# A change to a kernel

A Trainium2 kernel in raw Bass. Each change is traced through the code before it is run; then its result is given, and at the end why.

## The inputs

From the reference program:

~~~python
kernel_name = 'mk_seq_preln_d1_jaxref_r8_4bca52'
_drawn_inputs = setup_inputs
def setup_inputs(seed: int=0):
    np.random.seed(seed)
    _w = jnp.asarray
    def _L0_attn_setup():
        import jax, jax.numpy as jnp
        import numpy as np
        ROPE_BASE = 10000.0
        def _rope_tables(T, head_dim, dtype):
            inv_freq = 1.0 / ROPE_BASE ** (jnp.arange(0, head_dim, 2, dtype=jnp.float32) / head_dim)
            freqs = jnp.arange(T, dtype=jnp.float32)[:, None] * inv_freq[None, :]
            freqs = jnp.repeat(freqs, 2, axis=-1)
            return (jnp.cos(freqs).astype(dtype), jnp.sin(freqs).astype(dtype))
        def _rotate_half(x):
            x = x.reshape(x.shape[:-1] + (-1, 2))
            x1, x2 = (x[..., 0], x[..., 1])
            return jnp.stack((-x2, x1), axis=-1).reshape(x.shape[:-2] + (-1,))
        def _apply_rope(x, cos, sin):
            return x * cos[None, None] + _rotate_half(x) * sin[None, None]
        key = jax.random.key(seed)
        k1, k2, k3 = jax.random.split(key, 3)
        B, T, C = (4, 256, 128)
        x = jax.random.normal(k1, (B, T, C), dtype=jnp.float32)
        W_attn = jax.random.normal(k2, (C, 3 * C), dtype=jnp.float32) * 0.02
        W_proj = jax.random.normal(k3, (C, C), dtype=jnp.float32) * 0.02
        return {'x': x, 'W_attn': W_attn, 'W_proj': W_proj}
    _L0_attn_in = _L0_attn_setup()
    def _L0_ffn_setup():
        import jax, jax.numpy as jnp
        import numpy as np
        from jax.scipy.special import logsumexp
        EPS = 1e-06
        SINKHORN_ITERS = 8
        TEMPERATURE = 1.0
        def sinkhorn(logits):
            t = jnp.log(jnp.clip(logits, EPS)) / TEMPERATURE
            for _ in range(SINKHORN_ITERS):
                t = t - logsumexp(t, axis=-2, keepdims=True)
                t = t - logsumexp(t, axis=-1, keepdims=True)
            return jnp.exp(t)
        key = jax.random.key(seed)
        k1, k2, k3 = jax.random.split(key, 3)
        b, n, d, e, h = (4, 512, 128, 8, 1)
        x = jax.random.normal(k1, (b, n, d), dtype=jnp.float32)
        gate_w = jax.random.normal(k2, (h, d, e), dtype=jnp.float32)
        experts = jax.random.normal(k3, (e, d, d), dtype=jnp.float32) * 0.02
        return {'x': x, 'gate_w': gate_w, 'experts': experts}
    _L0_ffn_in = _L0_ffn_setup()
    _d = {'L0_attn_x': _L0_attn_in['x'], 'L0_attn_W_attn': _L0_attn_in['W_attn'], 'L0_attn_W_proj': _L0_attn_in['W_proj'], 'L0_ffn_gate_w': _L0_ffn_in['gate_w'], 'L0_ffn_experts': _L0_ffn_in['experts']}
    _x0 = _d['L0_attn_x']
    _d['L0_attn_x'] = jax.random.normal(jax.random.fold_in(jax.random.key(seed), 1), (8, 512, 128), dtype=_x0.dtype)
    del _x0
    return _d
def setup_inputs(seed=0):
    import zlib
    import numpy as np
    out = dict(_drawn_inputs(seed))
    spreads = {}
    factors = {'L0_attn_W_attn': 5.65, 'L0_attn_W_proj': 3.685}
    for name, (base, spread) in spreads.items():
        noise = np.random.default_rng([zlib.crc32(name.encode()), seed]).standard_normal(out[name].shape)
        drawn = base * np.exp(spread * noise) if base else spread * noise
        out[name] = jnp.asarray(drawn.astype(out[name].dtype))
    for name, factor in factors.items():
        out[name] = (out[name] * factor).astype(out[name].dtype)
    return out
~~~

## The kernel

This version passes the check below. Parts that the changes do not touch are left out, as marked.

~~~python
import numpy as np
import concourse.bass as bass
from concourse import mybir
from contextlib import ExitStack
F32 = mybir.dt.float32
F16 = mybir.dt.float16
BF16 = mybir.dt.bfloat16
U32 = mybir.dt.uint32
ACT = mybir.ActivationFunctionType
ALU = mybir.AluOpType
AX = mybir.AxisListType
B, T, C = 8, 512, 128
H, HD = 16, 8
E = 8
P = 128
TB = T // P
PAIRS = H // 2
# ... lines 18 to 24 left out
SLOTS = [[slice(0, 3), slice(3, 5), slice(5, 6)], [slice(1, 6, 2), slice(0, 5, 4), slice(2, 3)]]
PRODUCTS = len(Q_PART)
HEAD_ROWS = len(Q_PART) * HD
# ... lines 28 to 30 left out
EARLY = 1
VS = HD + 1
VKB = VS + H * 2 * VS + 32
STEP = [("w", 8), ("n", 0), ("n", 1), ("v", 0), ("u", 0), ("w", 9), ("x", 0), ("u", 1), ("u", 2),
        ("mx", 0), ("v", 3), ("u", 3), ("v", 1), ("v", 2), ("u", 4), ("c", 0), ("x", 1), ("u", 5),
        ("c", 1), ("u", 6), ("c", 2), ("x", 2), ("u", 7), ("c", 3), ("c", 4), ("c", 5), ("x", 3),
        ("ot", 0), ("c", 6), ("u", 8), ("c", 7), ("u", 9), ("x", 4)]
LAST_V = [i for kind, i in STEP if kind == "v"][-1]
EXTRAS = {(0, 1): ("k", 1), (1, 1): ("yT", -1), (1, 2): ("proj", -1), (1, 3): ("v", 1),
          (2, 1): ("xnT", 2), (2, 2): ("q", 2), (3, 2): ("xn2T", -1), (3, 3): ("logits", -1)}
TURN = [i ^ 16 for i in range(32)]
PRODUCT = {(2, "c", 5): (0, 2), (0, "c", 2): (1, 1)}
ROTATE = {(2, "c", 7): (0, 2), (0, "c", 4): (1, 1)}
CUT = {(3, "v", 1): (0, 0, 2), (3, "c", 4): (0, 1, 2), (0, "c", 1): (0, 2, 1),
       (1, "x", 0): (1, 0, 1), (1, "v", 1): (1, 1, 1), (1, "c", 1): (1, 2, 1)}
SUBTRACT = {(3, "c", 1): (0, 0, 2), (3, "c", 5): (0, 1, 2), (1, "u", 2): (1, 0, 1), (1, "u", 3): (1, 1, 1)}
# ... lines 47 to 54 stand in the diff
def planned(steps, done=()):
    def of(b):
        return {at: v[:-1] + (b + v[-1],) for at, v in steps.items() if 0 <= b + v[-1] < B and not (b == 0 and at in done)}
    return [of(b) for b in range(B)]
EXTRAS_OF = planned(EXTRAS, FIRST_K)
PRODUCT_OF = planned(PRODUCT, FIRST_K)
ROTATE_OF = planned(ROTATE, FIRST_K)
CUT_OF = planned(CUT)
SUBTRACT_OF = planned(SUBTRACT)
NORMALIZE_OF = planned(NORMALIZE)
UNITS = [[(3, i, 0)] for i in range(4)] + [[(2, i, 0), (0, i, 3 * P)] for i in range(4)] + \
        [[(1, 2 * i, 0), (1, 2 * i + 1, 2 * P)] for i in range(2)]
NU = len(UNITS)
# ... lines 68 to 75 left out
def _shared_bank_users():
    users = [("xnT", 0), ("xnT", 1)]
# ... lines 78 to 88 left out
BANK_TURN = _shared_bank_users()
# ... lines 90 to 92 left out
GATHER_BATCHES = -(-GATHERED // TB)
SINK = [(0, 6), (6, B)]
SINK_EARLY = 6
SUMS_AT = {(3, "v", LAST_V): 0, (3, "x", 3): 1}
ROWS_AT = T + 2 * B * E - 2 + E
# ... lines 98 to 104 left out
class Batch:
    def __init__(self, b):
        self.b, self.par, self.prev, self.nxt = b, b % 2, b > 0, b < B - 1
def build(nc, x_in, w_qkv, w_swap, w_proj, gate_w, experts, rope, tri, ident, small, out):
    ctx = ExitStack()
    with ctx:
        def sb(name, shape, dt=F32):
            return ctx.enter_context(nc.sbuf_tensor(name, shape, dt))
        def sem(name):
            return ctx.enter_context(nc.semaphore(name))
# ... lines 115 to 125 left out
        KZ = [[arena([P, PAIRS, T], BF16) for h in range(2)] for i in range(2)]
        QP = [arena([P, PAIRS, T], BF16) for i in range(2)]
# ... lines 128 to 134 left out
        ROPE = sb("ROPE", [P, 4, T])
# ... lines 136 to 138 left out
        SMALL = sb("SMALL", [P, ROWS_AT + TB * GATHER_BATCHES * E])
        RANKC = sb("RANKC", [P, 2 * B * E - 2], BF16)
        ONES = sb("ONES", [P, P])
        NHALF = sb("NHALF", [P, B * TB])
        ONER = sb("ONER", [2, PAIRS // 2, T], BF16)
        X = sb("X", [P, B * TB, C])
        LG = sb("LG", [P, B * TB, E])
        VP = [sb(f"VP{i}", [P, TB * VKB]) for i in range(2)]
        XN = sb("XN", [P, TB, C])
        XNT = sb("XNT", [P, T])
        ST = sb("ST", [P, B * TB, 6])
        MV = sb("MV", [P, B * TB, 2])
        RSTD = sb("RSTD", [P, B * TB])
# ... lines 152 to 169 left out
        PROD = [sb(f"PROD{h}", [P, TB, (hi - lo) * E]) for h, (lo, hi) in enumerate(SINK)]
# ... lines 171 to 178 left out
        TOPI = sb("TOPI", [B * E, TOPK], U32)
        TOPF = sb("TOPF", [B * E, 2, TOPK])
        IT = sb("IT", [P, B * E // 2])
        TOKEN = sb("TOKEN", [P, T], F16)
# ... lines 183 to 192 left out
        IDX = sb("IDX", [P, TB, GATHER_BATCHES], U32)
# ... lines 194 to 200 left out
        MB = ctx.enter_context(nc.psum_tensor("MB", [P, T], F32))
        MBH = MB[:, :].bitcast(BF16)
        MB4 = MB[:, :].rearrange("p (a c) -> p a c", a=TB)
        SUMS = (ROWP[2], MB)
        FIRSTB = ROWP + CH[0:2]
        EXPB = [CHB[:, 0:2 * T], ROWB[:, 0:2 * T]]
        DIRECTB = [(CH[0], CH[1]), (ROWP[0], ROWP[1]), (CH[2], PVB[:, :])]
        BITP = ROWP[2][:, 0:3 * B * TB].rearrange("p (k n) -> p k n", k=3)
        y_dram = nc.dram_tensor("expert_outputs", [1 + GATHERED * P * E, C], F32, kind="Internal").ap()
        xn2_dram = nc.dram_tensor("xn2_scratch", [B, P, T], F32, kind="Internal").ap()
        scratch = nc.dram_tensor("parts_scratch", [2, 2, PRODUCTS, HD, 2, PAIRS, T], BF16, kind="Internal").ap()
        ident_loaded = sem("ident_loaded")
        x_first = sem("x_first_loaded")
# ... lines 214 to 219 stand in the diff
        built = sem("constants_built")
        first_turned = sem("first_turned")
        one_rows = sem("one_rows_loaded")
        rows_ready = sem("score_rows_ready")
        row_max = sem("row_max_done")
        nmax_high = sem("minus_max_high")
        nmax_ready = sem("minus_max_ready")
        chunk_ready = sem("score_chunk_ready")
        exp_done = sem("exp_done")
        causal_done = sem("causal_done")
        pv_done = sem("pv_done")
        pv_copied = sem("pv_copied")
        misc_full = sem("misc_full")
        misc_free = sem("misc_free")
        ln_stats = sem("ln_stats")
        ln_rstd = sem("ln_rstd")
        xn_ready = sem("xn_ready")
# ... lines 237 to 239 left out
        resid = [sem("q_residual"), sem("k_residual")]
        part = [sem("q_part"), sem("k_part")]
        xn2_saved = sem("xn2_saved")
        stored = [sem("q_stored"), sem("k_stored")]
# ... lines 244 to 273 left out
        def store_part(queue, b, par, w, n):
            queue.wait_ge(part[w], 3 * b + n + 1)
            dst = scratch[w, par][SLOTS[w][n]].rearrange("s d h a t -> (d h a) s t")
            queue.dma_start(dst, PARTS[w][:, n:n + 1, :].to_broadcast([P, dst.shape[1], T])).then_inc(stored[w], 16)
        def load_rows(queue, b, par, w):
            queue.wait_ge(stored[w], 48 * b + 48)
            for h in range(2):
                rows = (QP[par] if w == 0 else KZ[par][h])[:, :, :].rearrange("p a t -> p (a t)")
                queue.dma_start(rows[HEAD_ROWS * h:HEAD_ROWS * h + HEAD_ROWS, :],
                                scratch[w, par, :, :, h].rearrange("s d a t -> (s d) (a t)")).then_inc(loaded[w], 16)
        def first_rows(queue, w, lo, hi):
            for h in range(2):
                rows = (QP[0] if w == 0 else KZ[0][h])[HEAD_ROWS * h:HEAD_ROWS * h + HEAD_ROWS, lo:hi, :]
                queue.dma_start(rows, scratch[w, 0, :, :, h, lo:hi, :].rearrange("s d a t -> (s d) a t")
                                ).then_inc((first_loaded if lo == 0 else loaded)[w], 16)
        @block.sync
        def _(sp):
            xv = x_in.rearrange("b (t p) c -> b p t c", p=P)
            Xv = [X[:, TB * b:TB * b + TB, :] for b in range(B)]
            sp.dma_start(Xv[0], xv[0]).then_inc(x_first, 16)
# ... lines 294 to 306 stand in the diff
            sp.wait_ge(stored[0], 48)
# ... lines 308 to 315 stand in the diff
                        sp.dma_start(KZ[i][h][r:r + 2, j:PAIRS:2, :], ONER[:, :, :]).then_inc(one_rows, 16)
            def one(bt):
                if bt.nxt:
                    for w, n in PART_ORDER:
                        store_part(sp, bt.b + 1, 1 - bt.par, w, n)
                    if bt.prev:
                        sp.wait_ge(chunk_ready, 4 * NC * bt.b)
                    load_rows(sp, bt.b + 1, 1 - bt.par, 0)
                    load_rows(sp, bt.b + 1, 1 - bt.par, 1)
                if bt.prev:
                    save_xn2(bt.b - 1)
            def save_xn2(b):
                sp.wait_ge(misc_free, BANK_TURN["xn2T", b] + 1)
                sp.dma_start(xn2_dram[bass.ds(b, 1), :, :].rearrange("a p t -> p (a t)"),
                             XN2S[:, :]).then_inc(xn2_saved, 16)
            batches(sp, one)
            def load_xn2(b):
                sp.dma_start(XS[b % 2][:, :], xn2_dram[b]).then_inc(xs_ready[b % 2], 16)
            sp.wait_ge(xn2_saved, 16 * (B - 1))
            load_xn2(0)
            load_xn2(1)
            save_xn2(B - 1)
            sp.wait_ge(built, 9)
            sp.dma_start(y_dram[0:1, :], NOTHING[:, :]).then_inc(y_saved, 16)
            def save_outputs(n):
                sp.wait_ge(y_copied, n + 1)
                sp.dma_start(y_dram[1 + P * E * n:1 + P * E * (n + 1), :].rearrange("(p e) c -> p (e c)", e=E),
                             YS[:, C * E * n:C * E * n + C * E]).then_inc(y_saved, 16)
            for b in range(2, B):
                for n in range(TB * (b - 2), min(TB * (b - 1), GATHERED)):
                    save_outputs(n)
                sp.wait_ge(y_full, TB * (b - 1))
                if b == B - 1:
                    sp.wait_ge(xn2_saved, 16 * B)
                load_xn2(b)
            for b in range(GATHER_BATCHES):
                sp.wait_ge(gathered[b], 16 * (min(TB * (b + 1), GATHERED) - TB * b))
                if GATHERED < TB * (b + 1):
                    sp.wait_ge(chain, selected_by(b))
                sp.dma_start(out[b].rearrange("(t p) c -> p t c", p=P), X[:, TB * b:TB * b + TB, :]).then_inc(out_saved, 16)
            sp.wait_ge(out_saved, 16 * B)
        @block.tensor
        def _(pe):
            def misc(name, n):
                if BANK_TURN[name, n] > 0:
                    pe.wait_ge(misc_free, BANK_TURN[name, n])
            def score_rows(b, par, s, u):
# ... lines 363 to 372 left out
                for qb, i, col in UNITS[u]:
                    pair, keys = 2 * s + i // 2, P * (qb + 1)
                    last = pe.matmul(ROWP[BANK[u]][:, col:col + keys], QP[par][0:ROWS_K, pair, P * qb:keys],
                                     KZ[par][i % 2][0:ROWS_K, pair, 0:keys], start=True, stop=True)
                last.then_inc(rows_ready, 1)
            def chunk(b, par, s, c):
                n = 4 * NC * b + NC * s + c
                if c == 0:
                    pe.wait_ge(misc_free, BANK_TURN["mx", 4 * b + s] + 1)
                if not isinstance(b, int) or n >= BACK[c]:
                    pe.wait_ge(exp_done, n + 1 - BACK[c])
                for i, kb, col in CHUNKS[c]:
                    pair, n = 2 * s + i // 2, T - P * kb
                    last = pe.matmul(CH[BANK[c]][:, col:col + n], KZ[par][i % 2][0:ALL_K, pair, P * kb:P * kb + P],
                                     QP[par][0:ALL_K, pair, P * kb:T], start=True, stop=True)
                last.then_inc(chunk_ready, 1)
            def values(b, par, s, kb):
# ... lines 390 to 392 left out
                for i in range(4):
                    c, col = AT[i, kb]
                    v = VKB * kb + VS * (1 - s % 2) + 2 * VS * (4 * s + i)
                    last = pe.matmul(PVB[32 * i:32 * i + 32, P * kb:T], VP[par][:, v:v + 32],
# ... lines 397 to 404 left out
            def out_transposed(b, s):
                misc("ot", 4 * b + s)
                pe.wait_ge(pv_copied, 2 * b + s // 2 + 1)
                transposes(lambda t: OT[:, P * t:P * t + P]).then_inc(misc_full, 1)
            def max_rows(b, s):
# ... lines 410 to 414 left out
                last.then_inc(misc_full, 1)
            def xn_transposed(b):
                misc("xnT", b)
                pe.wait_ge(xn_ready, b + 1)
                transposes(lambda t: XN[:, t, :]).then_inc(misc_full, 1)
            def project(b, name, weight):
                misc(name, b)
                pe.matmul(MB[:, :], weight, XNT[:, :], start=True, stop=True).then_inc(misc_full, 1)
            def q(b): project(b, "q", WQKV[:, 0:C])
            def k(b): project(b, "k", WQKV[:, C:2 * C])
            def by_tiles(b, name, src, weight, n):
# ... lines 426 to 429 left out
                last.then_inc(misc_full, 1)
            def v(b): by_tiles(b, "v", XNT, WQKV[:, 2 * C:3 * C], C)
            def y_transposed(b):
                misc("yT", b)
                transposes(lambda t: Y[:, t, :]).then_inc(misc_full, 1)
            def proj(b): by_tiles(b, "proj", YT, WPROJ[:, :], C)
            def xn2_transposed(b):
                misc("xn2T", b)
                pe.wait_ge(xn2_ready, b + 1)
                transposes(lambda t: XN2[:, t, :]).then_inc(misc_full, 1)
            def logits(b): by_tiles(b, "logits", XN2S, WGATE[:, :], E)
            extras = {"xnT": xn_transposed, "q": q, "k": k, "v": v,
                      "yT": y_transposed, "proj": proj, "xn2T": xn2_transposed, "logits": logits}
            def warm_up(n):
# ... lines 444 to 452 stand in the diff
            for t in range(TB):
# ... lines 454 to 470 stand in the diff
            def column_sums(h, i):
                pe.wait_ge(sink_prod[h], i + 1)
                n = TB * E * (SINK[h][1] - SINK[h][0])
                pe.matmul(SUMS[h][:, 0:n], ONES[:, :], PROD[h][:, :, :].rearrange("p t c -> p (t c)"),
                          start=True, stop=True).then_inc(sink_sum[h], 1)
            def one(bt):
                b, par = bt.b, bt.par
                for s in range(4):
                    nb, npar, ns = (b, par, s + 1) if s < 3 else (b + 1, 1 - par, 0)
                    vb, vpar, vs = (b, par, s - 1) if s > 0 else (b - 1, 1 - par, 3)
                    has_next, has_values = s < 3 or bt.nxt, s > 0 or bt.prev
                    for kind, i in STEP:
# ... lines 483 to 559 left out
            for j in range(B * E // 2):
                pe.wait_ge(onehot, j + 1)
                for t in range(TB):
                    last = pe.matmul(MB[:, B * E * t + 2 * j:B * E * t + 2 * j + 2], OH[j % 8][:, P * t:P * t + P],
                                     RANKC[:, MID:MID + 2], start=True, stop=True)
# ... lines 565 to 569 left out
        def _(act):
            def take(name, n, dst, src):
                act.wait_ge(misc_full, BANK_TURN[name, n] + 1)
                act.activation(dst, src, ACT.Copy).then_inc(misc_free, 1)
            def xn_taken(b): take("xnT", b, XNT[:, :], MB[:, :])
            def v_taken(b):
                dst = VP[b % 2][:, :].rearrange("p (t v) -> p t v", t=TB)[:, :, VS:VS + 2 * H * VS]
                act.wait_ge(misc_full, BANK_TURN["v", b] + 1)
                spread_v(dst, MB4).then_inc(misc_free, 1)
            def spread_v(dst, src):
                for t in range(TB):
                    last = act.activation(dst[:, t].rearrange("p (h d) -> p h d", d=2 * VS)[:, :, 0:HD],
                                          src[:, t].rearrange("p (h d) -> p h d", d=HD), ACT.Copy)
                return last
            def normalize_x2(b, lo, hi):
                if lo == 0:
                    act.wait_ge(ln2_rstd, b + 1)
                for t in range(lo, hi):
                    last = act.activation(XN2[:, t, :], X[:, bass.ds(TB * b + t, 1), :].rearrange("p a c -> p (a c)"),
                                          ACT.Identity, scale=RSTD2[:, t:t + 1], bias=SHIFT2[:, t:t + 1])
                if hi == TB:
# ... lines 591 to 596 left out
            def cut(w, i, b):
                act.wait_ge(resid[w], 3 * b + i + 1)
                if i == 0 and not (isinstance(b, int) and b == 0):
                    act.wait_ge(stored[w], 48 * b)
# ... lines 601 to 604 left out
                    act.wait_ge(pv_done, 4 * b + s - 1)
                act.activation(PT[s % 2][:, c, :], CH[BANK[c]], ACT.Exp).then_inc(exp_done, 1)
            def max_rows_taken(b, par, s):
                take("mx", 4 * b + s, QP[par][MAX_ROW:ALL_K, 2 * s:2 * s + 2, :],
                     MBH[MAX_ROW:ALL_K, 0:T].unsqueeze(1).to_broadcast([ALL_K - MAX_ROW, 2, T]))
            def values_taken(b, s):
                act.wait_ge(pv_done, 4 * b + s + 1)
                act.activation(OT[:, :], PVB[:, :], ACT.Copy).then_inc(pv_copied, 1)
            extras = {"xnT": xn_taken, "v": v_taken, "yT": y_taken, "xn2T": xn2_taken}
            xn_taken(0)
            act.wait_ge(ident_loaded, 16)
            act.activation(IDB[:, :], IDF[:, :], ACT.Copy).then_inc(built, 1)
            for i in range(3):
# ... lines 618 to 631 stand in the diff
                for s in range(4):
                    vb, vs = (bt.b, s - 1) if s > 0 else (bt.b - 1, 3)
                    for kind, i in STEP:
                        if kind == "c":
                            exps(bt.b, s, i)
                        elif kind == "w" and (s > 0 or bt.prev):
                            exps(vb, vs, i)
                        elif kind == "mx":
                            max_rows_taken(bt.b, bt.par, s)
                        elif (kind, i) == ("v", LAST_V) and s % 2 == 0 and (s > 0 or bt.prev):
                            values_taken(vb, vs)
                        elif kind == "x" and (s, i) in EXTRAS_OF[bt.b]:
                            name, of = EXTRAS_OF[bt.b][s, i]
# ... lines 645 to 648 left out
                        if bt.prev and (s, kind, i) in NORMALIZE2:
# ... lines 650 to 664 left out
            for b in (5, 6, 4, 7):
                act.wait_ge(chain, selected_by(b))
                act.dma_start(out[b].rearrange("(t p) c -> p t c", p=P), X[:, TB * b:TB * b + TB, :]).then_inc(out_saved, 16)
        @block.gpsimd
        def _(pool):
            pool.memset(NHALF[:, :], -0.5)
            pool.memset(NOTHING[:, :], 0.0)
            pool.drain()
            pool.memset(ONES[:, :], 1.0).then_inc(built, 1)
            def rstd(n, stats, mv, dst, shift, done):
                pool.wait_ge(stats, n)
                pool.nop(nofuse=True)
                pool.tensor_scalar(dst, mv[:, :, 1], LN_EPS, None, ALU.add)
                if shift is not None:
                    pool.tensor_scalar(shift, mv[:, :, 0], -1.0, None, ALU.mult)
                pool.drain()
                last = pool.tensor_tensor(dst, dst, NHALF[:, 0:dst.shape[1]], ALU.pow)
                if shift is not None:
                    pool.drain()
                    last = pool.tensor_tensor(shift, shift, dst, ALU.mult)
                last.then_inc(done, 1)
            def normalize_x(lo, hi, b):
                if lo == 0:
                    pool.wait_ge(misc_full, BANK_TURN["xnT", b - 1] + 1)
                for t in range(lo, hi):
                    n = TB * b + t
                    last = pool.tensor_scalar(XN[:, t, :], X[:, n, :], MV[:, n, 0:1], RSTD[:, n:n + 1],
                                              ALU.subtract, ALU.mult)
                if hi == TB:
                    last.then_inc(xn_ready, 1)
            def sine_product(w, b):
                pool.wait_ge(misc_free, BANK_TURN["qk"[w], b] + 1)
                pool.nop(nofuse=True)
                pool.tensor_tensor(TS[w][:, :], TS[w][:, :], ROPE[:, 2 * w + 1, :], ALU.mult)
            def rotate(w, b):
                pool.drain()
                if not (isinstance(b, int) and b == 0):
                    pool.wait_ge(part[w], 3 * b)
                pool.tensor_tensor(RES[w][:, :], TC[w][:, :], TS[w][:, :], ALU.add).then_inc(resid[w], 1)
            def subtract(w, i, b):
                pool.wait_ge(part[w], 3 * b + i + 1)
                pool.tensor_tensor(RES[w][:, :], RES[w][:, :], PARTS[w][:, i, :], ALU.subtract).then_inc(resid[w], 1)
            def causal(b, s, z):
                c = z + 2 if z >= 2 else 2 * z + 1
                pool.wait_ge(exp_done, 4 * NC * b + NC * s + c + 1)
                pool.nop(nofuse=True)
                if z < 2:
                    v = PT[s % 2][:, c - 1:c + 1, 0:P]
                else:
                    cols = [col // P for _, _, col in CHUNKS[c]]
# ... lines 715 to 726 stand in the diff
                pool.nop(nofuse=True)
                pool.tensor_tensor(TS[w][:, :], TS[w][:, :], ROPE[:, 2 * w + 1, :], ALU.mult)
                rotate(w, 1)
            subtract(0, 0, 1)
            subtract(0, 1, 1)
            def one(bt):
                for s in range(4):
                    for kind, i in STEP:
                        vb, vs = (bt.b, s - 1) if s > 0 else (bt.b - 1, 3)
                        if kind == "c" and (i >= 4 or i % 2 == 1):
                            causal(bt.b, s, i - 2 if i >= 4 else i // 2)
                        if kind == "w" and (s > 0 or bt.prev):
                            causal(vb, vs, i - 2)
# ... lines 740 to 743 left out
                        if (s, kind, i) in SUBTRACT_OF[bt.b]:
                            subtract(*SUBTRACT_OF[bt.b][s, kind, i])
                        if (s, kind, i) in NORMALIZE_OF[bt.b]:
                            normalize_x(*NORMALIZE_OF[bt.b][s, kind, i])
                        if not bt.prev and (s, kind, i) == RSTD2_AT:
                            rstd(3 + B - 1 - PRESENT, ln_stats, MV[:, (PRESENT + 1) * TB:], RSTD[:, (PRESENT + 1) * TB:], None,
                                 ln_rstd)
                            pool.drain()
                        if bt.prev and (s, kind, i) == RSTD2_AT:
                            rstd(bt.b, ln2_stats, MV2, RSTD2[:, :], SHIFT2[:, :], ln2_rstd)
            batches(pool, one)
            causal(B - 1, 3, 6)
            causal(B - 1, 3, 7)
            rstd(B, ln2_stats, MV2, RSTD2[:, :], SHIFT2[:, :], ln2_rstd)
            pool.wait_ge(y_saved, 16 * (GATHERED + 1))
            pool.wait_ge(index_ready, 1)
            for n in range(GATHERED):
                pool.indirect_dma_start(X[:, n, :], None, y_dram[:, :],
                                        bass.IndirectOffsetOnAxis(ap=IDX[:, n % TB, n // TB:n // TB + 1], axis=0),
                                        compute_op=ALU.add).then_inc(gathered[n // TB], 16)
# ... lines 764 to 770 stand in the diff
                for t, x in enumerate(tiles):
                    dve.bn_stats(out=st[:, t, :], in_=x)
                dve.drain()
                for t in range(len(tiles)):
                    last = dve.bn_aggr(out=mv[:, t, :], in_=st[:, t, :])
                last.then_inc(done, 1)
            def turn(b, name, w):
                if b > 0:
                    dve.wait_ge(resid[w], 3 * b - 2)
                dve.wait_ge(misc_full, BANK_TURN[name, b] + 1)
                dve.tensor_tensor(TC[w][:, :], MB[:, :], ROPE[:, 2 * w, :], ALU.mult)
                dve.stream_shuffle(TS[w][:, :], MB[:, :], TURN).then_inc(misc_free, 1)
            def row_maxima(b, s, u):
# ... lines 784 to 792 left out
            def minus_max(b, s, half):
                mx = MX[s % 2][:, :].rearrange("p (a h) -> p a h", h=2)
                if half == 0:
                    dve.wait_ge(row_max, NU * (4 * b + s + 1))
                    dve.tensor_scalar(NMX[:, :, :, 0], mx, -1.0, None, ALU.mult).then_inc(nmax_high, 1)
                else:
                    dve.wait_ge(nmax_high, 4 * b + s + 1)
                    dve.scalar_tensor_tensor(out=NMX[:, :, :, 1], in0=mx, scalar=-1.0, in1=NMX[:, :, :, 0],
                                             op0=ALU.mult, op1=ALU.subtract).then_inc(nmax_ready, 1)
            def out_taken(b, s):
                o = MB[:, :].rearrange("p (t i r) -> p t i r", t=TB, i=4)
                dve.wait_ge(misc_full, BANK_TURN["ot", 4 * b + s] + 1)
                dve.reciprocal(RSUM[:, :, :, :], o[:, :, :, HD:HD + VS + 1:VS])
                dve.drain()
                for g in range(2):
                    c = 32 * (s - 1 + g)
                    y = Y[:, :, c:c + 32].rearrange("p t (i d) -> p t i d", i=4)
                    last = dve.tensor_tensor(y, o[:, :, :, VS * g:VS * g + HD],
                                             RSUM[:, :, :, g].unsqueeze(3).to_broadcast([P, TB, 4, HD]), ALU.mult)
                last.then_inc(misc_free, 1)
            def add_attention(b):
                dve.wait_ge(misc_full, BANK_TURN["proj", b] + 1)
                xt = X[:, bass.ds(4 * b, TB), :].rearrange("p t c -> p (t c)")
                dve.tensor_tensor(xt, MB[:, :], xt, ALU.add).then_inc(misc_free, 1)
            def statistics2(b):
                dve.wait_ge(misc_free, BANK_TURN["proj", b] + 1)
                dve.nop(nofuse=True)
                statistics([tile_of(b, t) for t in range(TB)], ST2, MV2, ln2_stats)
            def clip_logits(b):
                dve.wait_ge(misc_full, BANK_TURN["logits", b] + 1)
                dve.tensor_scalar(LG[:, bass.ds(4 * b, TB), :].rearrange("p t e -> p (t e)"),
# ... lines 824 to 841 stand in the diff
                if i % 2 == 1:
                    last.then_inc(first_turned, 1)
            def first_sum(w):
                dve.wait_ge(first_turned, w + 1)
                dve.tensor_tensor(RES[w][:, :], TC[w][:, :], TS[w][:, :], ALU.add).then_inc(resid[w], 1)
            def first_subtract(w, i):
                dve.wait_ge(part[w], i + 1)
                dve.tensor_tensor(RES[w][:, :], RES[w][:, :], PARTS[w][:, i, :], ALU.subtract).then_inc(resid[w], 1)
            def second_turn(w):
# ... lines 851 to 859 stand in the diff
            first_turn(2)
            first_turn(3)
            first_sum(1)
# ... lines 863 to 883 stand in the diff
                lo, hi = SINK[h]
                bs = slice(lo, hi)
                return (KT[:, bs, :, :], SCALED[:, bs, :, :],
                        PROD[h][:, :, :].rearrange("p t (b e) -> p b t e", e=E),
                        RINV[:, TB * lo:TB * hi], RSC[:, TB * lo:TB * hi], CSC[:, bs, :], CSUM[:, bs, :],
                        GATES[:, :, bs, :].rearrange("p t b e -> p b t e"))
            def rows(v, h):
                lo, hi = SINK[h]
                return v.rearrange("p (b t) -> p b t", t=TB).unsqueeze(3).to_broadcast([P, hi - lo, TB, E])
            def begin(h):
                lo, hi = SINK[h]
                lg = LG[:, TB * lo:TB * hi, :]
                kt, _, prod, rinv, rsc, _, _, _ = halves(h)
                dve.tensor_reduce(out=rsc, in_=lg, axis=AX.X, op=ALU.max)
                dve.drain()
                dve.reciprocal(rinv, rsc)
                dve.drain()
                dve.tensor_tensor(kt, lg.rearrange("p (b t) e -> p b t e", t=TB), rows(rinv, h), ALU.mult)
                dve.drain()
                dve.tensor_tensor(prod, kt, rows(rsc, h), ALU.mult).then_inc(sink_prod[h], 1)
            def rescale(i, h, steps):
                lo, hi = SINK[h]
                last = i == SINKHORN_ITERS - 1
                kt, scaled, prod, rinv, rsc, csc, csum, gates = halves(h)
                for step in steps:
                    if step == 0:
                        dve.wait_ge(sink_sum[h], i + 1)
                        blocks = SUMS[h][:, 0:TB * E * (hi - lo)].rearrange("p (t b e) -> p b e t", t=TB, e=E)
                        dve.tensor_reduce(out=csum, in_=blocks, axis=AX.X, op=ALU.add).then_inc(sink_step[h], 1)
# ... lines 913 to 915 left out
                    elif step == 2:
                        dve.wait_ge(sink_step[h], 5 * i + 2)
                        dve.tensor_tensor(scaled, kt, csc.unsqueeze(2).to_broadcast([P, hi - lo, TB, E]),
                                          ALU.mult).then_inc(sink_step[h], 1)
                    elif step == 3:
                        dve.wait_ge(sink_step[h], 5 * i + 3)
                        dve.tensor_reduce(out=rinv, in_=scaled.rearrange("p b t e -> p (b t) e"),
                                          axis=AX.X, op=ALU.add).then_inc(sink_step[h], 1)
# ... lines 924 to 926 left out
                    else:
                        dve.wait_ge(sink_step[h], 5 * i + 5)
                        dve.tensor_tensor(gates if last else prod, scaled if last else kt, rows(rsc, h),
                                          ALU.mult).then_inc(sink_prod[h], 1)
            def one(bt):
                b, par = bt.b, bt.par
                for s in range(4):
                    nb, npar, ns = (b, par, s + 1) if s < 3 else (b + 1, 1 - par, 0)
                    has_next, has_values = s < 3 or bt.nxt, s > 0 or bt.prev
                    for kind, i in STEP:
                        if kind == "u" and has_next:
                            row_maxima(nb, ns, i)
                        elif kind == "n":
                            minus_max(b, s, i)
                        elif kind == "ot" and has_values and s % 2 == 0:
                            out_taken(*((b, s - 1) if s > 0 else (b - 1, 3)))
                        elif kind == "x" and (s, i) in EXTRAS_OF[b]:
                            name, of = EXTRAS_OF[b][s, i]
                            if name in extras:
                                extras[name](of)
# ... lines 947 to 952 stand in the diff
                            dve.drain()
                            begin(0)
                        if not bt.nxt and (s, kind, i) in SUMS_AT:
                            rescale(SUMS_AT[s, kind, i], 0, range(6))
            batches(dve, one)
            rescale(2, 0, range(6))
            out_taken(B - 1, 3)
            rescale(3, 0, range(6))
            add_attention(B - 1)
            statistics2(B - 1)
            rescale(4, 0, range(6))
            rescale(5, 0, range(6))
            clip_logits(B - 1)
            dve.drain()
# ... lines 967 to 999 left out
            dve.drain()
            for j in range(B * E // 2):
                if j >= 8:
                    dve.wait_ge(onehot_used, j - 7)
                dve.tensor_scalar(OH[j % 8][:, :], TOKEN[:, :], IT[:, j:j + 1], None, ALU.is_equal).then_inc(onehot, 1)
            dve.tensor_scalar(OPEN[:, :, :], GATES[:, :, :, :].rearrange("p t b e -> p (t b) e"), 0.5, None, ALU.is_gt)
            dve.wait_ge(onehot_used, B * E // 2)
            numbers = SMALL[:, T + 2 * B * E - 2:T + 2 * B * E - 2 + E].unsqueeze(1).to_broadcast([P, TB * B, E])
            dve.scalar_tensor_tensor(out=KEY[:, :, :], in0=MB[:, 0:TB * B * E].rearrange("p (t e) -> p t e", e=E),
                                     scalar=float(E), in1=numbers, op0=ALU.mult, op1=ALU.add)
            dve.drain()
            dve.tensor_reduce(out=KMAX[:, :], in_=KEY[:, :, :], axis=AX.X, op=ALU.max)
            dve.drain()
            dve.tensor_scalar(KMAX[:, :], KMAX[:, :], float(E) - 0.5, None, ALU.max)
            dve.drain()
            dve.tensor_tensor(HARD[:, :, :], KEY[:, :, :], KMAX[:, :].unsqueeze(2).to_broadcast([P, TB * B, E]),
                              ALU.is_equal)
            dve.drain()
            dve.tensor_tensor(W[:, :], HARD[:, :, :].rearrange("p t e -> p (t e)"),
                              OPEN[:, :, :].rearrange("p t e -> p (t e)"), ALU.mult).then_inc(w_ready, 1)
            dve.drain()
            rows = SMALL[:, ROWS_AT:ROWS_AT + TB * GATHER_BATCHES * E].rearrange("p (t b e) -> p t b e", t=TB, e=E)
            won = W[:, :].rearrange("p (t b e) -> p t b e", t=TB, b=B)[:, :, 0:GATHER_BATCHES, :]
            dve.tensor_tensor(PICK[:, :, :, :], won, rows, ALU.mult)
            dve.drain()
            dve.tensor_reduce(out=IDXF[:, :, :], in_=PICK[:, :, :, :], axis=AX.X, op=ALU.max)
            dve.drain()
# ... lines 1027 to 1031 left out
            dve.tensor_reduce(out=WON[:, :], in_=W[:, :].rearrange("p (n e) -> p n e", e=E), axis=AX.X, op=ALU.max)
            dve.wait_ge(bits_found, 1)
            def halve(b, t, k):
# ... lines 1035 to 1043 left out
                dve.copy_predicated(low, mask.bitcast(U32).to_broadcast([P, width]), high).then_inc(chain, 1)
            def add_selected(b, t):
                n = TB * b + t
                y = outputs(n, 0) if b < DIRECT else DIRECTB[(n - STORED) % 3][0][:, 0:C]
                dve.scalar_tensor_tensor(out=X[:, n, :], in0=y, scalar=WON[:, B * t + b:B * t + b + 1], in1=X[:, n, :],
                                         op0=ALU.mult, op1=ALU.add).then_inc(chain, 1)
# ... lines 1050 to 1069 left out
def _layout():
    d, half, pair = np.meshgrid(np.arange(HD), np.arange(2), np.arange(PAIRS), indexing="ij")
    cols = ((2 * pair + half) * HD + d).reshape(-1)
    swap = ((2 * pair + half) * HD + (d ^ 1)).reshape(-1)
    inv = (np.float32(1.0) / np.float32(10000.0) ** (np.arange(0, HD, 2, dtype=np.float32) / np.float32(HD)))
# ... lines 1075 to 1079 left out
    scale = np.float32(1.0) / np.sqrt(np.float32(HD))
    rope = np.stack([c * scale, s * scale, c, s], axis=1).astype(np.float32)
# ... lines 1082 to 1092 left out
    return cols, swap, rope, tri, small
def kernel(L0_attn_x, L0_attn_W_attn, L0_attn_W_proj, L0_ffn_gate_w, L0_ffn_experts):
    import concourse.bacc as _bacc
    from concourse.bass_utils import run_bass_kernel_spmd as _run
    cols, swap, rope, tri, small = _layout()
    w = np.asarray(L0_attn_W_attn)
    arrays = {
# ... lines 1100 to 1105 left out
        "rope": rope, "tri": tri, "ident": np.eye(P, dtype=np.float32), "small": small,
# ... lines 1107 to 1114 left out
~~~

## The check

Each version is built for the chip and then run in the instruction-level simulator with its race detector on. The run must end, and the outputs must be finite and agree with the reference within bounds. A version can fail by a data race, a semaphore race, a deadlock, NaN or inf, wrong values, a read of memory that it has not written, or a refusal by the build. The simulator fills memory that was never written with NaN and refuses most reads of bytes that still belong to an earlier tile.

## Change 1, to the kernel above

~~~diff
--- before.py
+++ after.py
@@ -47,8 +47,9 @@
 NORMALIZE = {(0, "c", 7): (0, 2, 2), (1, "c", 7): (2, 4, 2)}
 PART_ORDER = [(0, 0), (0, 1), (0, 2), (1, 0), (1, 1), (1, 2)]
 FIRST_K = {(0, 1), (0, "c", 2), (0, "c", 4)}
-FIRST_STATISTICS = {(0, "x", 3): 5, (1, "x", 2): 6, (1, "c", 3): 7}
-PRESENT = 4
+FIRST_STATISTICS = {(0, "x", 3): 4, (1, "x", 2): 5, (1, "c", 3): 6, (1, "x", 4): 7}
+TABLES_CAST = (0, "x", 4)
+PRESENT = 3
 STATISTICS2 = (1, "c", 3)
 RSTD2_AT = (2, "x", 0)
 NORMALIZE2 = {(2, "c", 7): (0, 2), (3, "v", 1): (2, 4)}
@@ -214,6 +215,8 @@
         x_second = sem("x_second_loaded")
         x_rest = sem("x_rest_loaded")
         weights = sem("weights_loaded")
+        rope_loaded = sem("rope_loaded")
+        later_clear = sem("later_buffers_clear")
         tables = sem("tables_loaded")
         later_weights = sem("later_weights_loaded")
         first_full = sem("first_projections")
@@ -294,13 +297,14 @@
             sp.dma_start(IDF[:, :], ident).then_inc(ident_loaded, 16)
             sp.dma_start(WQKV[:, :], w_qkv).then_inc(weights, 16)
             sp.dma_start(WSWAP[:, :], w_swap).then_inc(weights, 16)
-            sp.dma_start(ROPE[:, :, :], rope).then_inc(weights, 16)
+            sp.dma_start(Xv[1], xv[1]).then_inc(x_second, 16)
+            sp.dma_start(ROPE[:, :, :], rope).then_inc(rope_loaded, 16)
             sp.dma_start(TRI[:, :], tri).then_inc(tables, 16)
             sp.dma_start(SMALL[:, :], small).then_inc(tables, 16)
             sp.dma_start(WPROJ[:, :], w_proj).then_inc(later_weights, 16)
             sp.dma_start(WGATE[:, :], gate_w).then_inc(later_weights, 16)
-            for b in range(1, B):
-                sp.dma_start(Xv[b], xv[b]).then_inc(x_second if b <= EARLY else x_rest, 16)
+            for b in range(1 + EARLY, B):
+                sp.dma_start(Xv[b], xv[b]).then_inc(x_rest, 16)
             sp.dma_start(WEXP[:, :, :], experts.rearrange("e d o -> d e o")).then_inc(later_weights, 16)
             for w, n in ((0, 0), (1, 0), (0, 1), (1, 1), (0, 2)):
                 store_part(sp, 0, 0, w, n)
@@ -308,8 +312,10 @@
             first_rows(sp, 0, 0, 2)
             sp.wait_ge(stored[1], 48)
             first_rows(sp, 0, 2, PAIRS)
-            sp.wait_ge(built, 9)
+            sp.wait_ge(built, 5)
             for i in range(2):
+                if i == 1:
+                    sp.wait_ge(later_clear, 2)
                 for h in range(2):
                     for j in range(2):
                         r = MAX_ROW + 4 * j + 2 * h
@@ -444,9 +450,9 @@
                 for _ in range(n):
                     pe.transpose(PVB[:, 0:P], IDF[:, :], IDF[:, :])
             pe.wait_ge(ident_loaded, 16)
-            warm_up(18)
+            warm_up(20)
             xn_transposed(0)
-            pe.wait_ge(weights, 48)
+            pe.wait_ge(weights, 32)
             pe.wait_ge(misc_free, 1)
             for w, bank in zip((WQKV[:, 0:C], WSWAP[:, 0:C], WQKV[:, C:2 * C], WSWAP[:, C:2 * C]), FIRSTB):
                 pe.matmul(bank, w, XNT[:, :], start=True, stop=True).then_inc(first_full, 1)
@@ -454,17 +460,16 @@
                 last = pe.matmul(FIRSTB[4][:, C * t:C * t + C], XNT[:, P * t:P * t + P], WQKV[:, 2 * C:3 * C],
                                  start=True, stop=True)
             last.then_inc(first_full, 1)
-            pe.wait_ge(ln_rstd, 2)
-            warm_up(8)
+            warm_up(4)
             xn_transposed(1)
+            warm_up(16)
             pe.wait_ge(misc_free, BANK_TURN["xnT", 1] + 1)
             pe.wait_ge(first_turned, 2)
             pe.matmul(CH[0], WQKV[:, 0:C], XNT[:, :], start=True, stop=True).then_inc(first_full, 1)
             pe.matmul(CH[2], WQKV[:, C:2 * C], XNT[:, :], start=True, stop=True).then_inc(first_full, 1)
             pe.wait_ge(later_weights, 48)
-            pe.wait_ge(built, 9)
-            pe.wait_ge(stored[1], 48)
-            warm_up(16)
+            pe.wait_ge(built, 5)
+            warm_up(8)
             for u in range(NU):
                 score_rows(0, 0, 0, u)
             pe.wait_ge(one_rows, 128)
@@ -618,14 +623,15 @@
                 cut(0, i, 0)
                 cut(1, i, 0)
             store_part(act, 0, 0, 1, 2)
-            act.wait_ge(built, 9)
+            xn_taken(1)
+            act.wait_ge(built, 5)
+            act.wait_ge(stored[1], 48)
+            first_rows(act, 1, 0, 2)
+            first_rows(act, 1, 2, PAIRS)
+            act.wait_ge(later_clear, 4)
             act.wait_ge(first_full, 5)
             spread_v(VP[0][:, :].rearrange("p (t v) -> p t v", t=TB)[:, :, VS:VS + 2 * H * VS],
                      FIRSTB[4].rearrange("p (a c) -> p a c", a=TB))
-            act.wait_ge(stored[1], 48)
-            first_rows(act, 1, 0, 2)
-            first_rows(act, 1, 2, PAIRS)
-            xn_taken(1)
             cut(0, 0, 1)
             cut(0, 1, 1)
             def one(bt):
@@ -715,12 +721,20 @@
                     v = PT[s % 2][:, c, :].rearrange("p (a t) -> p a t", a=TB)[:, 0:TB:cols[1] - cols[0], :]
                 pool.affine_select(out=v, in_=v, pattern=[[0, 2], [1, P]], compare_op=ALU.is_ge, fill=0.0,
                                    base=0, channel_multiplier=-1).then_inc(causal_done, 1)
+            pool.memset(ONER[:, :, :], 1.0).then_inc(built, 1)
+            pool.memset(KZ[0][1][:, :, :].rearrange("p a t -> p (a t)").bitcast(U32), 0).then_inc(built, 1)
             rstd(1, ln_stats, MV[:, 0:TB], RSTD[:, 0:TB], None, ln_rstd)
-            pool.wait_ge(xn_ready, 1)
-            pool.memset(ONER[:, :, :], 1.0).then_inc(built, 1)
+            rstd(2, ln_stats, MV[:, TB:2 * TB], RSTD[:, TB:2 * TB], None, ln_rstd)
+            pool.drain()
+            normalize_x(0, TB, 1)
+            pool.wait_ge(resid[1], 3)
+            for h in range(2):
+                pool.memset(KZ[1][h][:, :, :].rearrange("p a t -> p (a t)").bitcast(U32), 0).then_inc(later_clear, 1)
             for i in range(2):
-                pool.memset(KZ[i][1][:, :, :].rearrange("p a t -> p (a t)").bitcast(U32), 0).then_inc(built, 1)
-            rstd(2, ln_stats, MV[:, TB:2 * TB], RSTD[:, TB:2 * TB], None, ln_rstd)
+                pool.memset(VP[i][:, :], 0.0)
+                pool.drain()
+                ones = VP[i][:, :].rearrange("p (t v) -> p t v", t=TB)[:, :, VS:VS + 2 * H * VS]
+                pool.memset(ones.rearrange("p t (h d) -> p t h d", d=2 * VS)[:, :, :, HD], 1.0).then_inc(later_clear, 1)
             rstd(3, ln_stats, MV[:, 2 * TB:(PRESENT + 1) * TB], RSTD[:, 2 * TB:(PRESENT + 1) * TB], None, ln_rstd)
             for w in range(2):
                 pool.wait_ge(first_turned, 3 + w)
@@ -764,7 +778,6 @@
         @block.vector
         def _(dve):
             dve.memset(KZ[0][0][:, :, :].rearrange("p a t -> p (a t)").bitcast(U32), 0).then_inc(built, 1)
-            dve.memset(KZ[1][0][:, :, :].rearrange("p a t -> p (a t)").bitcast(U32), 0).then_inc(built, 1)
             def tile_of(b, t):
                 return X[:, bass.ds(4 * b + t, 1), :].rearrange("p a c -> p (a c)")
             def statistics(tiles, st, mv, done):
@@ -824,18 +837,18 @@
                                   MB[:, 0:TB * E], CLIP_EPS, None, ALU.max).then_inc(misc_free, 1)
             extras = {"q": lambda b: turn(b, "q", 0), "k": lambda b: turn(b, "k", 1),
                       "proj": add_attention, "logits": clip_logits}
+            def later_statistics(lo, hi):
+                tiles = slice(TB * lo, TB * hi)
+                statistics([X[:, t, :] for t in range(TB * lo, TB * hi)], ST[:, tiles], MV[:, tiles], ln_stats)
             dve.wait_ge(x_first, 16)
             statistics([X[:, t, :] for t in range(TB)], ST[:, 0:TB], MV[:, 0:TB], ln_stats)
             dve.wait_ge(ln_rstd, 1)
             for t in range(TB):
                 last = dve.tensor_scalar(XN[:, t, :], X[:, t, :], MV[:, t, 0:1], RSTD[:, t:t + 1], ALU.subtract, ALU.mult)
             last.then_inc(xn_ready, 1)
-            for i in range(2):
-                dve.memset(VP[i][:, :], 0.0)
-                dve.drain()
-                ones = VP[i][:, :].rearrange("p (t v) -> p t v", t=TB)[:, :, VS:VS + 2 * H * VS]
-                dve.memset(ones.rearrange("p t (h d) -> p t h d", d=2 * VS)[:, :, :, HD], 1.0).then_inc(built, 1)
-            dve.wait_ge(weights, 48)
+            dve.wait_ge(x_second, 16)
+            later_statistics(1, 2)
+            dve.wait_ge(rope_loaded, 16)
             def first_turn(i):
                 dve.wait_ge(first_full, i + 1)
                 last = dve.tensor_tensor((TC, TS)[i % 2][i // 2][:, :], FIRSTB[i], ROPE[:, i, :], ALU.mult)
@@ -851,9 +864,6 @@
                 dve.wait_ge(first_full, 6 + w)
                 dve.tensor_tensor(TC[w][:, :], CH[2 * w], ROPE[:, 2 * w, :], ALU.mult)
                 dve.stream_shuffle(TS[w][:, :], CH[2 * w], TURN).then_inc(first_turned, 1)
-            def later_statistics(lo, hi):
-                tiles = slice(TB * lo, TB * hi)
-                statistics([X[:, t, :] for t in range(TB * lo, TB * hi)], ST[:, tiles], MV[:, tiles], ln_stats)
             first_turn(0)
             first_turn(1)
             first_sum(0)
@@ -863,21 +873,11 @@
             for i in range(2):
                 first_subtract(0, i)
                 first_subtract(1, i)
-            dve.wait_ge(x_second, 16)
-            later_statistics(1, 2)
-            dve.wait_ge(tables, 32)
-            dve.tensor_copy(RANKC[:, :], SMALL[:, T:T + 2 * B * E - 2])
-            dve.tensor_copy(TOKEN[:, :], SMALL[:, 0:T])
-            dve.wait_ge(misc_full, BANK_TURN["xnT", 0] + 1)
-            dve.wait_ge(ln_rstd, 2)
-            for t in range(TB):
-                n = TB + t
-                last = dve.tensor_scalar(XN[:, t, :], X[:, n, :], MV[:, n, 0:1], RSTD[:, n:n + 1], ALU.subtract, ALU.mult)
-            last.then_inc(xn_ready, 1)
             dve.wait_ge(x_rest, 16 * (B - 1 - EARLY))
             later_statistics(2, PRESENT + 1)
             second_turn(0)
             second_turn(1)
+            dve.wait_ge(tables, 32)
             for u in range(NU):
                 row_maxima(0, 0, u)
             def halves(h):
@@ -947,6 +947,9 @@
                         if not bt.prev and (s, kind, i) in FIRST_STATISTICS:
                             n = FIRST_STATISTICS[s, kind, i]
                             later_statistics(n, n + 1)
+                        if not bt.prev and (s, kind, i) == TABLES_CAST:
+                            dve.tensor_copy(RANKC[:, :], SMALL[:, T:T + 2 * B * E - 2])
+                            dve.tensor_copy(TOKEN[:, :], SMALL[:, 0:T])
                         if bt.prev and (s, kind, i) == STATISTICS2:
                             statistics2(b - 1)
                         if not bt.nxt and (s, kind, i) == (3, "n", 1):
~~~

### Trace

1. Hunks in order.
 - Constants: `FIRST_STATISTICS` gains a fourth entry, `TABLES_CAST` is new, `PRESENT` goes from 4 to 3.
 - Semaphores: `rope_loaded` and `later_clear` are new.
 - SP loads: `Xv[1]` moves ahead of `ROPE`, and `ROPE` counts on its own semaphore.
 - SP one-rows: `built` wait 9 becomes 5, and `later_clear` 2 is awaited for i == 1.
 - PE: `weights` 48 becomes 32, warm-up counts change, waits on `ln_rstd` and `stored[1]` are removed, and `built` 9 becomes 5.
 - ACT: `xn_taken(1)` and `first_rows` move before `spread_v`; `built` 5 and `later_clear` 4 are awaited.
 - Pool: clears of `KZ[1]` and `VP` arrive, with `normalize_x(0, TB, 1)`.
 - DVE: `KZ[1][0]`, the `VP` clears and the batch-1 normalization leave; statistics and casts move.

2. Statistics counts. `ln_stats` gets 1 from batch 0, 2 from `later_statistics(1, 2)` and 3 from `later_statistics(2, PRESENT + 1)`, which is batches 2 and 3. Four planned entries, for batches 4 to 7, bring it to 7. Pool waits for `3 + B - 1 - PRESENT` = 3 + 8 - 1 - 3 = 7 at (2, "x", 0). The last entry sits at (1, "x", 4), which exists in `STEP` and comes earlier. The counts agree, and `MV[:, 16:]` holds exactly batches 4 to 7.

3. Weights. `WQKV` and `WSWAP` add 16 each to `weights`, so 32 is the new total and PE's wait means both have landed. DVE awaits `rope_loaded` 16 before `first_turn` reads `ROPE`. Pool's first `sine_product`-like read follows `first_turned` 3, itself after that DVE wait. `x_second` has one DMA, 16; `x_rest` has six, matching `16 * (B - 1 - EARLY)`. No gap here.

4. Is `XN` for batch 1 ordered? `normalize_x(0, TB, 1)` waits `misc_full` at `BANK_TURN["xnT", 0] + 1`, so PE's transposes of batch 0 have finished reading `XN`. The preceding `rstd(2, ...)` awaited `ln_stats` 2, and `pool.drain()` stands between its write of `RSTD` and the read. `xn_ready` becomes 2, which `xn_transposed(1)` awaits. Closed, including the removed PE wait on `ln_rstd`, which `xn_ready` subsumes.

5. Does `xn_taken(1)` overwrite `XNT` while the value projection still reads it? ACT no longer has `first_full` 5 in front of it. It does wait for the `misc_full` of the batch-1 transposes, which PE issues after those matmuls. The Trainium skill's TensorE page states that matmuls start and complete in program order, so the fifth projection has ended by then.

6. Does `CH[1]`, which is `FIRSTB[4]`, get overwritten before `spread_v` reads it? PE next writes `CH[0]` and `CH[2]`, after `first_turned` 2. A chunk with c == 0 waits for `misc_free` of `("mx", 0)`, which ACT increments inside `one`, after `spread_v` in its program. The later chunks follow it on PE. That holds.

7. `later_clear`: Pool alone increments it, in order `KZ[1][0]`, `KZ[1][1]`, `VP[0]`, `VP[1]`. SP at 2 has both `KZ[1]` buffers clear, and ACT at 4 has both `VP` buffers with their ones. Pool's wait `resid[1]` 3 is met by `first_sum(1)` and two `first_subtract(1, i)`, which need ACT's cuts and not Pool's clears. No cycle arises at start-up. What `arena` overlaps is in omitted lines.

8. The casts of `RANKC` and `TOKEN` now run at (0, "x", 4), after DVE's `tables` 32 wait in front of `row_maxima`. The printed reads of both, in the one-hot stage, come at the end: `TOKEN` by DVE itself, and `RANKC[:, MID:MID + 2]` by PE after `onehot`. Both follow the casts.

9. Now `built`, by hand. Before: Pool `ONES` 1, DVE `KZ[0][0]` and `KZ[1][0]` 2, ACT `IDB` 1, Pool `ONER` 1, Pool `KZ[0][1]` and `KZ[1][1]` 2, DVE `VP` 2. That is 9, the constant in the old waits. After: `ONES` 1, `KZ[0][0]` 1, `IDB` 1, `ONER` 1, `KZ[0][1]` 1, so 5. The four others now raise `later_clear`.

10. Do all readers of `built` follow? The SP one-row wait, PE's and ACT's are changed to 5. SP has another, after `save_xn2(B - 1)`:
 `sp.wait_ge(built, 9)`
 `sp.dma_start(y_dram[0:1, :], NOTHING[:, :]).then_inc(y_saved, 16)`
 No hunk covers it: the hunk at line 308 ends in the one-row loop and the next begins at line 444, with the same +6 shift on both sides. It still asks for 9.

11. Could some omitted line raise `built` four more times? The printed increments of the passing version already total exactly 9, and the new waits treat 5 as the complete set. No printed line adds any. The maximum is therefore 5.

12. Consequence. SP runs through `batches(sp, one)`, loads `XS` for batches 0 and 1, saves the last `xn2`, then stops at 5 against 9 for ever. The row of zeros is never stored, `save_outputs` never runs, and `load_xn2(2)` is never issued. Pool stands at `pool.wait_ge(y_saved, 16 * (GATHERED + 1))`, and no output leaves from SP. No instruction downstream of these waits can raise `built`, so the stall is independent of the schedule.

13. Weighing: the start-up moves close by `xn_ready`, `misc_full`, `later_clear` and PE's program order, and no race shows in the printed lines before the stall. The leftover `sp.wait_ge(built, 9)` is certain on every schedule. The forecast is a hang: SP waits for a count of 9 on a semaphore that ends at 5.

Verdict before the run: it deadlocks (chance of passing: 3 in 100).

### Result

The version deadlocked.

~~~text
DeadlockException: Deadlock detected!
simulate(): machine quiescent with 29 timeline(s) still parked — deadlock:
  core 0 I-247: parked on SemWait { wait: SyncWait { sync_type: semaphore, id: 110, ant_name: Some("constants_built"), wait_mode: sem_ge_imm, wait_value: Some(9), wait_reg: None }, receive_overhead_ns: 0 }
  core 0 I-3367: parked on SemWait { wait: SyncWait { sync_type: semaphore, id: 156, ant_name: Some("xn2_even_loaded"), wait_mode: sem_ge_imm, wait_value: Some(32), wait_reg: None }, receive_overhead_ns: 12 }
  core 0 I-4722: parked on SemWait { wait: SyncWait { sync_type: semaphore, id: 158, ant_name: Some("expert_outputs"), wait_mode: sem_ge_imm, wait_value: Some(9), wait_reg: None }, receive_overhead_ns: 8 }
  core 0 I-5800: parked on SemWait { wait: SyncWait { sync_type: semaphore, id: 162, ant_name: Some("expert_outputs_saved"), wait_mode: sem_ge_imm, wait_value: Some(240), wait_reg: None }, receive_overhead_ns: 8 }
[cut]
~~~

## Trying a fix

Step 10 already found this fault. The message's first line, I-247 parked on `constants_built` for 9, is SP's wait before the `NOTHING` store; step 9 counts 5 increments. The waits at 32, 9 and 240 on the other semaphores follow from that stall. The wait needs 5.

~~~diff
--- before.py
+++ after.py
@@ -342,5 +342,5 @@
             load_xn2(1)
             save_xn2(B - 1)
-            sp.wait_ge(built, 9)
+            sp.wait_ge(built, 5)
             sp.dma_start(y_dram[0:1, :], NOTHING[:, :]).then_inc(y_saved, 16)
             def save_outputs(n):
~~~

With 5 the wait is met by the five remaining increments. `NOTHING` is still covered, since Pool drains before the `ONES` memset raises `built`, and 5 cannot be reached without that increment. The store then raises `y_saved`, and SP goes on to `save_outputs` and `load_xn2(2)`. The stall came late, so the start-up moves have already run without a reported race. What remains is a race or wrong values in the tail, which the change touches only through the casts. Chance of passing: 88 in 100.

The patched version passed the check.

The run confirms that 5 satisfies SP's last wait on `built` and that no second fault shows in the simulator; the patched version was not run on a chip. The patch cures the fault, since 5 is all that remains and includes the increment behind Pool's drain, and it gives up nothing of the change. That the parked waits for 32 on `xn2_even_loaded` and for 9 on `expert_outputs` follow from the stall is likely only, as the lines with those waits are left out. Wrong values were not confined to the tail either: a run that deadlocks ends before its outputs are compared, so the values made by the start-up moves were first checked by this pass.

## Why change 1 failed

The deciding rule comes from the code and the message: a wait above the sum of all increments of its semaphore cannot be met. Before the change the clears of `KZ[1]` and `VP` raised `built` too, so the total equalled what SP's last wait asked for. A chip would hang too, by the same arithmetic (not run).

The trace in hindsight. The forecast was right. Steps 9 to 11 decided it, and they hold. Step 11 rested on left-out lines not adding four increments; the parked wait for 9 settles that. Step 7 left the overlap of `arena` buffers open, and step 8 covered only printed reads of `RANKC`; the pass of the patched version, which differs from the failing one in one line, shows no fault there in the simulator, and says nothing of a chip.

To carry over. When a change takes increments off a semaphore, recount that semaphore's total and check every wait on it through the end of each engine's program, including waits no hunk touches.
